# A change to a kernel

A Trainium2 kernel in raw Bass. Each change is traced through the code before it is run; then its result is given, and at the end why.

## The inputs

The reference program's inputs, by name, type and shape:

~~~text
L0_attn_a_x: float32 [1, 2048, 128]
L0_attn_a_W_K: float32 [16, 64, 128]
L0_attn_a_W_Q: float32 [16, 64, 128]
L0_attn_a_W_V: float32 [16, 64, 128]
L0_attn_a_W_O: float32 [128, 1024]
L0_attn_b_w_qkv: float32 [384, 128]
L0_attn_b_b_qkv: float32 [384]
L0_attn_b_w_out: float32 [128, 128]
L0_attn_b_b_out: float32 [128]
L0_ffn_w_red: float32 [128, 16]
L0_ffn_wg: float32 [8, 16]
L0_ffn_w1: float32 [8, 128, 512]
L0_ffn_b1: float32 [8, 512]
L0_ffn_w2: float32 [8, 512, 128]
L0_ffn_b2: float32 [8, 128]
~~~

## The kernel

This version passes the check below. Parts that the changes do not touch are left out, as marked.

~~~python
from contextlib import ExitStack
import concourse.bass as bass
from concourse import mybir
F32 = mybir.dt.float32
F32R = mybir.dt.float32r
BF16 = mybir.dt.bfloat16
I32 = mybir.dt.int32
U32 = mybir.dt.uint32
ALU = mybir.AluOpType
ACT = mybir.ActivationFunctionType
AX = mybir.AxisListType
P = 128
BANK = 512
MASKED = -1e30
LN_EPS = 1e-5
class Shapes:
    def __init__(self, x, w_k, w_g, w_1):
        self.T, self.D = x.shape[1], x.shape[2]
        self.H, self.DH = w_k.shape[0], w_k.shape[1]
        self.NT = self.T // P
        self.NC = self.T // BANK
        self.TPC = BANK // P
        self.PAIRS = self.H * self.DH // P
        self.HL = 16
        self.E, self.GD = w_g.shape
        self.FCH = w_1.shape[2] // P
        self.SLOTS = -(-(self.NT + self.E - 1) // 4) * 4
def make_identity(pool, tile, done, ready):
    pool.memset(tile, 0.0).then_inc(done, 1)
    pool.wait_ge(done, 1)
    pool.affine_select(out=tile, in_=tile, compare_op=ALU.not_equal, fill=1.0, base=0,
                       pattern=[[-1, P]], channel_multiplier=1).then_inc(ready, 1)
def attention(nc, shp, keep, x_in, w_k, w_q, w_v, w_o, fetch):
# ... lines 34 to 43 stand in the diff
        return row(u) // TPC + 1
    def width(u, c):
        return min(BANK, (row(u) + 1) * P - c * BANK)
# ... lines 47 to 73 stand in the diff
        for w in range(UNITS + 1):
            ns = chunks(w) if w < UNITS else 0
            ne = chunks(w - 1) if w else 0
            opens = w % 4 == 1 and w > 4
            fill = []
            if opens:
                j = w // 4 - 1
                lens = [max(chunks(u) if u < UNITS else 0, chunks(u - 1)) for u in range(w, w + 4)]
                items = back_of(j)
                fill = [rest[:2], rest[2:3], rest[3:4], rest[4:]] if len(rest) > 2 else [rest]
                if j < STEPS - 2 and chunks(4 * (j + 2)) == NC:
                    items, rest = items[:-LATE], items[-LATE:]
# ... lines 86 to 109 stand in the diff
        def sb(name, shape, dt=F32):
            return ctx.enter_context(nc.sbuf_tensor("at_" + name, shape, dt))
        sems = []
        def sem(name):
            sems.append(nc.alloc_semaphore("at_" + name))
# ... lines 115 to 186 stand in the diff
                pool.memset(maskb[:, :], 0.0).then_inc(s_c2, 1)
# ... lines 188 to 194 stand in the diff
                        last = pool.tensor_copy(fix[:, :], wT[n][:, bass.ds(pair, 1), :].rearrange("d a f -> d (a f)"))
                    last.then_inc(s_wfix, 1)
                projection_weights(0)
                with pool.Fori(0, PAIRS - 1) as pair:
                    pool.wait_ge(s_proj, N_PJ * (pair + 1))
                    projection_weights(pair + 1)
            @block.vector
            def _(dve):
                dve.wait_ge(s_xin, 16)
# ... lines 204 to 206 left out
                    dve.wait_ge(s_stat, t + 1)
                    dve.bn_aggr(mv[:, t, :], stats[:, t, :]).then_inc(s_aggr, 1)
                dve.wait_ge(s_std, 1)
                dve.reciprocal(rstd[:, :], rstd[:, :]).then_inc(s_rstd, 1)
                dve.wait_ge(s_rstd, 1)
                for t in range(NT):
                    dve.tensor_scalar(xn[:, t, :], x[:, t, :], mv[:, t, 0:1], rstd[:, t:t + 1],
                                      ALU.subtract, ALU.mult).then_inc(s_xn, 1)
                def run(items, pair, made):
# ... lines 216 to 258 stand in the diff
                            dve.wait_ge(s_acc2, STEPS * pair + j + 2)
                            for t in (2 * j, 2 * j + 1):
                                last = dve.bn_stats(stats[:, t, :], x[:, t, :])
                            last.then_inc(s_stat, 1)
                            dve.wait_ge(s_stat, NT + j + 1)
# ... lines 264 to 280 stand in the diff
                with dve.Fori(0, PAIRS - 1) as pair:
                    run(order, pair, pair + 1)
                run(last_order, PAIRS - 1, PAIRS)
            @block.scalar
            def _(act):
                act.wait_ge(s_aggr, NT)
                act.activation(rstd[:, :], mv[:, :, 1], ACT.Sqrt, bias=keep["eps"][:, 0:1]).then_inc(s_std, 1)
# ... lines 288 to 337 stand in the diff
                            last.then_inc(s_hi, 1)
# ... lines 339 to 347 stand in the diff
                run(last_order, PAIRS - 1, PAIRS)
            @block.tensor
            def _(pe):
                pe.wait_ge(s_const, 3)
# ... lines 352 to 368 stand in the diff
                    if before is None:
                        before, made = max(same), made - 1
                    if before >= V_FIRST:
                        pe.wait_ge(s_v, N_V * made + before - V_FIRST + 1)
# ... lines 373 to 436 stand in the diff
                                free_bank(N_SC + i, pair, made)
                            pe.matmul(ring[(N_SC + i) % RING][:, :], (wk_fix, wq_fix)[kind][:, :], xnT[:, c * BANK:(c + 1) * BANK],
                                      start=True, stop=True).then_inc(s_proj, 1)
                        elif it[0] == "vproject":
                            m = it[1]
                            free_bank(V_FIRST + m, pair, made)
                            bank = ring[BANKS[V_FIRST + m]]
                            wv = wT["v"][:, bass.ds(made, 1), :].rearrange("d a f -> d (a f)")
                            for b in range(TPC):
                                t = m * TPC + b
                                last = pe.matmul(bank[:, b * P:(b + 1) * P], xnT[:, t * P:(t + 1) * P], wv, start=True, stop=True)
                            last.then_inc(s_vproj, 1)
                run(opening, 0, 0, True)
                with pe.Fori(0, PAIRS - 1) as pair:
                    run(order, pair, pair + 1, False)
                run(last_order, PAIRS - 1, PAIRS, False)
        nc.clear_and_free_semaphores(sems)
        nc.all_engine_barrier()
def layernorm_steps(keep, shp, stats, mv, rstd, s_stat, s_aggr, s_std, s_rstd):
    x = keep["x"]
    def on_vector(dve):
# ... lines 458 to 463 left out
        dve.reciprocal(rstd[:, :], rstd[:, :]).then_inc(s_rstd, 1)
        dve.wait_ge(s_rstd, 1)
    def on_scalar(act):
        act.wait_ge(s_aggr, shp.NT)
        act.activation(rstd[:, :], mv[:, :, 1], ACT.Sqrt, bias=keep["eps"][:, 0:1]).then_inc(s_std, 1)
    return on_vector, on_scalar
def skewed(eng, tiles, ring, offsets, emit):
    deepest = max(offsets.values())
    head = -(-(deepest + ring) // ring) * ring
    def peeled(steps):
        for n in steps:
            for stage, off in offsets.items():
                if 0 <= n - off < tiles:
# ... lines 477 to 485 left out
def ffn(nc, shp, keep, tag, w_red, w_g, scratch_in, scratch_out, has_stats, out=None):
    T, D, NT, NC, TPC = shp.T, shp.D, shp.NT, shp.NC, shp.TPC
    E, GD, FCH, SLOTS = shp.E, shp.GD, shp.FCH, shp.SLOTS
    x, ident, wall = keep["x"], keep["ident"], keep["wall"]
# ... lines 490 to 492 left out
    with ExitStack() as ctx:
        def sb(name, shape, dt=F32):
            return ctx.enter_context(nc.sbuf_tensor(tag + name, shape, dt))
        sems = []
        def sem(name):
            sems.append(nc.alloc_semaphore(tag + name))
            return sems[-1]
        ps = [ctx.enter_context(nc.psum_tensor(f"{tag}ps{i}", [P, BANK], F32)) for i in range(8)]
        stats, rstd, mv = sb("stats", [P, NT, 6]), sb("rstd", [P, NT]), keep["mv"]
        xn, xnT = sb("xn", [P, NT, D + 1]), sb("xnT", [D, T])
# ... lines 503 to 510 left out
        over, tiles, ends, starts = sb("over", [P, E, NT]), sb("tiles", [P, E]), sb("ends", [P, E]), sb("starts", [P, E])
# ... lines 512 to 520 left out
        s_stat, s_aggr, s_std, s_rstd = sem("s_stat"), sem("s_aggr"), sem("s_std"), sem("s_rstd")
        s_gin, s_xn, s_xnTp, s_xnT = sem("s_gin"), sem("s_xn"), sem("s_xnTp"), sem("s_xnT")
        s_wg, s_wgsq, s_wgn, s_wgTp, s_wgT = sem("s_wg"), sem("s_wgsq"), sem("s_wgn"), sem("s_wgTp"), sem("s_wgT")
        s_gateP, s_gate, s_lg, s_sub, s_ex = sem("s_gateP"), sem("s_gate"), sem("s_lg"), sem("s_sub"), sem("s_ex")
        s_hot, s_rank, s_chain, s_pos, s_slot = sem("s_hot"), sem("s_rank"), sem("s_chain"), sem("s_pos"), sem("s_slot")
        s_ids, s_ready, s_scat, s_wgr, s_sum, s_out = sem("s_ids"), sem("s_ready"), sem("s_scat"), sem("s_wgr"), sem("s_sum"), sem("s_out")
        s_xs = [sem(f"s_xs{k}") for k in range(U)]
        s_xsTp, s_xsT, s_w, s_h, s_gelu, s_y, s_ys = (sem(n) for n in ("s_xsTp", "s_xsT", "s_w", "s_h", "s_gelu", "s_y", "s_ys"))
        s_store = [sem(f"s_store{k}") for k in range(U)]
        s_got = [sem(f"s_got{c}") for c in range(NC)]
# ... lines 531 to 537 left out
        with nc.Block() as block:
            @block.sync
            def _(sp):
                sp.dma_start(wred[:, :], w_red).then_inc(s_gin, 16)
                sp.dma_start(wg[:, :], w_g).then_inc(s_wg, 16)
                sp.wait_ge(s_scat, 16 * NT)
                def emit(stage, turn, c):
                    s, k = U * turn + c, c % U
                    if static_tile(turn, c) is None or c >= U:
                        sp.wait_ge(s_xsT, s - U + 1)
                    sp.dma_start(xs[k][:, :], scratch_in[bass.ds(s * P, P), :]).then_inc(s_xs[k], 16)
                skewed(sp, SLOTS, U, {"load": 0}, emit)
                for k in range(U):
                    sp.wait_ge(s_store[k], 16 * (SLOTS // U))
                by_chunk = [ap.rearrange("(c t p) d -> c p t d", p=P, t=TPC) for ap in [scratch_out[0:T, :]] + ([] if out is None else [out])]
                for c in range(NC):
                    sp.dma_start(got[:, c * TPC:(c + 1) * TPC, :], by_chunk[0][c]).then_inc(s_got[c], 16)
# ... lines 555 to 560 left out
            def _(pool):
# ... lines 562 to 576 left out
            def _(dve):
# ... lines 578 to 599 left out
                def statistics(c):
                    rows = range(c * TPC, (c + 1) * TPC)
# ... lines 602 to 608 left out
                for c in range(NC):
                    if not has_stats and c + 1 < NC:
                        statistics(c + 1)
                    rows = slice(c * TPC, (c + 1) * TPC)
# ... lines 613 to 674 left out
            def _(act):
                for c in range(NC):
                    if not has_stats:
                        act.wait_ge(s_aggr, (c + 1) * TPC)
                    rows = slice(c * TPC, (c + 1) * TPC)
# ... lines 680 to 688 left out
                def emit(stage, turn, c):
# ... lines 690 to 692 left out
                    for f in range(FCH):
                        last = act.activation(hT[k][:, f, :], ps[2 + c % 2][:, f * P:(f + 1) * P], ACT.Gelu,
                                              bias=wfix[k][:, B1.start + f:B1.start + f + 1])
# ... lines 696 to 698 left out
            def _(pe):
# ... lines 700 to 749 left out
def linear_attention(nc, shp, keep, w_qkv, b_qkv, w_out, b_out):
    D, NT = shp.D, shp.NT
# ... lines 752 to 756 left out
    x, ident = keep["x"], keep["ident"]
    with ExitStack() as ctx:
        def sb(name, shape, dt=F32):
            return ctx.enter_context(nc.sbuf_tensor("li_" + name, shape, dt))
# ... lines 761 to 763 left out
        def sem(name):
            sems.append(nc.alloc_semaphore("li_" + name))
            return sems[-1]
        sums_ps = ctx.enter_context(nc.psum_tensor("li_sums", [P, 3 * BANK], F32))
        xT_ps, z_ps, qT_ps, st_ps, y_ps = (ctx.enter_context(nc.psum_tensor("li_" + n, [P, BANK], F32))
# ... lines 769 to 779 left out
        xn, xT = pair("xn", [P, D]), pair("xT", [D, P])
# ... lines 781 to 787 left out
        s_c, s_const, s_init = sem("s_c"), sem("s_const"), sem("s_init")
        s_stat, s_aggr, s_std, s_rstd = sem("s_stat"), sem("s_aggr"), sem("s_std"), sem("s_rstd")
        s_wTp, s_wT, s_dcopy = sem("s_wTp"), sem("s_wT"), sem("s_dcopy")
        s_xn, s_xTp, s_xT, s_z, s_neg, s_ex, s_v, s_qk = (sem(n) for n in ("s_xn", "s_xTp", "s_xT", "s_z", "s_neg", "s_ex", "s_v", "s_qk"))
# ... lines 792 to 798 left out
        with nc.Block() as block:
            @block.sync
            def _(sp):
# ... lines 802 to 806 left out
            def _(pool):
# ... lines 808 to 823 left out
                def emit(stage, turn, c):
                    t, k = U * turn + c, c % U
                    if stage == "bias":
                        pool.wait_ge(s_xn, t + 1)
                        rows = x[:, bass.ds(t, 1), :].rearrange("p a d -> p (a d)")
# ... lines 829 to 844 left out
            def _(dve):
                ln_vector(dve)
                dve.wait_ge(s_const, 2 * U + 3)
                def emit(stage, turn, c):
                    t, k = U * turn + c, c % U
                    if stage == "norm":
                        rows = x[:, bass.ds(t, 1), :].rearrange("p a d -> p (a d)")
                        mean = mv[:, bass.ds(t, 1), 0:1].rearrange("p a b -> p (a b)")
                        dve.tensor_scalar(xn[k][:, :], rows, mean, rstd[:, bass.ds(t, 1)], ALU.subtract, ALU.mult).then_inc(s_xn, 1)
                    elif stage == "y":
                        dve.wait_ge(s_out, t + 1)
                        dve.wait_ge(s_xb, t + 1)
                        rows = x[:, bass.ds(t, 1), :].rearrange("p a d -> p (a d)")
# ... lines 858 to 879 left out
            def _(act):
# ... lines 881 to 908 left out
            def _(pe):
# ... lines 910 to 963 left out
def prepare(nc, shp, keep, f_w1, f_b1, f_w2, f_b2, scratch_ins):
    E, FCH, D, NT, SLOTS = shp.E, shp.FCH, shp.D, shp.NT, shp.SLOTS
# ... lines 966 to 968 left out
    with nc.Block() as block:
        @block.vector
        def _(dve):
# ... lines 972 to 978 left out
        def _(pool):
# ... lines 980 to 992 left out
    def fetch(sp):
        sp.wait_ge(s_z, 2)
        for scratch in scratch_ins:
            rows = scratch.rearrange("(s p) d -> p s d", p=P)
# ... lines 997 to 1007 left out
def bass_hybrid_layers(nc, a_x, w_k, w_q, w_v, w_o, b_wqkv, b_bqkv, b_wout, b_bout,
                       f_wred, f_wg, f_w1, f_b1, f_w2, f_b2, out):
    shp = Shapes(a_x, w_k, f_wg, f_w1)
    NT, D, E = shp.NT, shp.D, shp.E
# ... lines 1012 to 1014 left out
    with ExitStack() as ctx:
        def sb(name, shape, dt=F32):
            return ctx.enter_context(nc.sbuf_tensor(name, shape, dt))
        keep = {
            "x": sb("x", [P, NT, D]), "ident": sb("ident", [P, P]), "eps": sb("eps", [P, 1]), "zeros": sb("zeros", [P, D]),
            "wall": sb("wall", [P, E, 2 * hid + shp.FCH + D]),
            "wall_cols": (slice(0, hid), slice(hid, 2 * hid), slice(2 * hid, 2 * hid + shp.FCH),
                          slice(2 * hid + shp.FCH, 2 * hid + shp.FCH + D)),
            "restart": sb("restart", [P, E, NT]), "full": sb("full", [P, E, NT]), "prio": sb("prio", [P, NT, E]),
            "slots": sb("slots", [1, shp.SLOTS, E]), "unused": sb("unused", [P, shp.SLOTS], U32), "mv": sb("mv", [P, NT, 2]), "ones8": sb("ones8", [P, E]),
            "before": sb("before", [P, P], BF16), "all": sb("all", [P, P], BF16),
        }
        for n in ("s_z", "s_c", "s_scratch", "s_wall"):
            keep[n] = ctx.enter_context(nc.semaphore(n))
# ... lines 1029 to 1037 left out
def kernel(**inputs):
# ... lines 1039 to 1044 left out
    for name in _INS:
        a = _np.ascontiguousarray(inputs[name])
        arrays[f"in_{name}_dram"] = a
        args.append(nc.dram_tensor(f"in_{name}_dram", a.shape, _mybir.dt.from_np(a.dtype), kind="ExternalInput").ap())
    for i, (shape, dtype) in enumerate(_OUTS):
        dt = _mybir.dt.from_np(_np.dtype(dtype))
        args.append(nc.dram_tensor(f"out_{i}_dram", shape, dt, kind="ExternalOutput").ap())
# ... lines 1052 to 1055 left out
~~~

## The check

Each version is built for the chip and then run in the instruction-level simulator with its race detector on. The run must end, and the outputs must be finite and agree with the reference within bounds. A version can fail by a data race, a semaphore race, a deadlock, NaN or inf, wrong values, a read of memory that it has not written, or a refusal by the build. The simulator fills memory that was never written with NaN and refuses most reads of bytes that still belong to an earlier tile.

## Change 1, to the kernel above

~~~diff
--- before.py
+++ after.py
@@ -34,10 +34,9 @@
     T, D, DH, NT, NC, TPC, PAIRS = shp.T, shp.D, shp.DH, shp.NT, shp.NC, shp.TPC, shp.PAIRS
     x, ident = keep["x"], keep["ident"]
     SCALE = float(DH) ** -0.5
-    RING = 5
+    RING, BACK_RING = 4, 2
     STEPS = NT // 2
     UNITS = 4 * STEPS
-    SLOTS = 8
     def row(u):
         return u // 4 * 2 + u % 4 // 2
     def chunks(u):
@@ -47,27 +46,26 @@
     first_chunk = [sum(chunks(b) for b in range(u)) for u in range(UNITS + 1)]
     N_SC = first_chunk[UNITS]
     first_group = [j * (j + 1) // 2 for j in range(STEPS + 1)]
-    N_GR = first_group[STEPS]
-    N_PJ = 2 * NC
+    N_KEY = 2 * first_group[STEPS]
+    K_PART, Q_PART = 0, 1
+    PROJECT = [(Q_PART, c) for c in range(NC - 1)] + [(K_PART, c) for c in range(NC)] + [(Q_PART, NC - 1)]
+    N_PJ = len(PROJECT)
     N_V = NC
     V_FIRST = N_SC + N_PJ
     V_BANKS = [RING - 2, RING - 1] * (N_V // 2)
     BANKS = [use % RING for use in range(V_FIRST)] + V_BANKS
+    def key_group(j, h, g):
+        return 2 * (first_group[j] + g) + h
     def back_of(j):
         items = []
         for g in range(j + 1):
-            items += [("turn", j, 0, g), ("turn", j, 1, g)]
+            items += [("keys", j, 0, g), ("keys", j, 1, g)]
             if g:
                 items += [("value", j, g - 1, 0), ("value", j, g - 1, 1)]
         return items + [("value", j, j, 0), ("value", j, j, 1), ("leave", j)]
     def spread(items, weights):
         ends = [round(len(items) * sum(weights[:i]) / sum(weights)) for i in range(len(weights) + 1)]
         return [items[a:b] for a, b in zip(ends, ends[1:])]
-    def slot_weights(n, opens):
-        w = [1] * n
-        return [0] * ((n + 1) // 2) + w[(n + 1) // 2:] if opens and n > 1 else w
-    def exp_slot(c, ne):
-        return max(c - 1, 0)
     LATE = 4
     def issue_order(projections):
         order, rest = [], []
@@ -86,24 +84,26 @@
                 else:
                     rest = []
                 rest = rest + [("out", j), ("add", j)]
-                dealt = spread(items, [v for i, n in enumerate(lens) for v in slot_weights(n, i == 0)])
+                dealt = spread(items, [v for i, n in enumerate(lens)
+                                       for v in ([0] * ((n + 1) // 2) + [1] * (n // 2) if i == 0 and n > 1 else [1] * n)])
             for k in range(max(ns, ne)):
                 if k < ns:
                     order.append(("score", w, k))
-                if opens and k == 0:
-                    order.append(("sums", j))
                 order += fill.pop(0) if fill else []
                 order += dealt.pop(0) if w > 4 else []
-                order += [("exp", w - 1, c) for c in range(ne) if exp_slot(c, ne) == k]
         j = STEPS - 1
         if not projections:
-            order += [("sums", j), ("out", j - 1), ("add", j - 1)] + back_of(j) + [("out", j), ("add", j)]
+            order += [("out", j - 1), ("add", j - 1)] + back_of(j) + [("out", j), ("add", j)]
             return [it for item in order for it in ([item, ("stats", item[1])] if item[0] == "add" else [item])]
-        order += [("project", 0), ("sums", j), ("project", 1), ("out", j - 1), ("add", j - 1), ("low", 0)]
-        for i, items in enumerate(spread(back_of(j), [1] * (N_PJ - 2))):
-            order += [("project", i + 2)] + items + [("low", i + 1)]
+        order += [("project", 0), ("project", 1), ("low", 0), ("out", j - 1), ("add", j - 1), ("project", 2), ("low", 1)]
+        made = NC - 1
+        for item in back_of(j):
+            order.append(item)
+            if item[0] == "keys" and item[2] == 1 and item[3] % (TPC // 2) == TPC // 2 - 1:
+                order += [("project", made), ("low", made - 1)]
+                made += 1
         values = [("vproject", m) for m in range(N_V)]
-        return order + values[:1] + [("low", N_PJ - 1)] + values[1:2] + [("out", j), ("add", j)] + values[2:]
+        return order + [("project", made), ("low", made - 1)] + values[:1] + [("low", made)] + values[1:2] + [("out", j), ("add", j)] + values[2:]
     order, last_order = issue_order(True), issue_order(False)
     opening = [(step, i) for i in range(N_PJ) for step in ("project", "low")] + [("vproject", m) for m in range(N_V)]
     with ExitStack() as ctx:
@@ -115,72 +115,83 @@
             return sems[-1]
         ps = [ctx.enter_context(nc.psum_tensor(f"at_ps{i}", [P, BANK], F32)) for i in range(8)]
         ring = ps[:RING]
-        turn_ps = ps[RING:RING + 2]
-        z_ps = ps[RING + 2][:, 0:2 * P]
-        o_ps = [ps[RING + 2][:, 2 * D:4 * D], ps[RING + 2][:, 0:2 * D]]
+        back_ps = ps[RING:RING + BACK_RING]
+        VH = DH + 1
+        z_ps = [bank[0:VH, 0:2 * P] for bank in ps[6:8]]
+        o_ps = [[bank[:, i * (BANK // 2):i * (BANK // 2) + D + 1] for i in range(2)] for bank in ps[6:8]]
         stats = sb("stats", [P, NT, 6])
         mv = keep["mv"]
         rstd = sb("rstd", [P, NT])
+        xn = sb("xn", [P, NT, D])
         xnT = sb("xnT", [D, T])
+        wnat = {n: sb("wnat_" + n, [P, PAIRS, P]) for n in "qkv"}
+        wnat_o = sb("wnat_o", [P, PAIRS * P])
         wT = {n: sb("wT_" + n, [P, PAIRS, P]) for n in "qkv"}
-        wo_bd = sb("wo_bd", [P, PAIRS, 2, D])
+        wo1 = sb("wo1", [VH, PAIRS, 2, D + 1])
         wq_fix, wk_fix = sb("wq_fix", [D, P]), sb("wk_fix", [D, P])
         k_st = [sb(f"k_st{h}", [P, T], F32R) for h in range(2)]
-        q_parts = [sb(f"q_parts{h}", [P, 2, T], F32R) for h in range(2)]
-        q_hi, q_lo = ([q[:, i, :] for q in q_parts] for i in range(2))
-        v = sb("v", [P, NT, P])
-        prob = [[sb(f"prob{k}{i}", [P, T - P * (i < 2)]) for i in range(4)] for k in range(2)]
-        wnat = {n: prob[0][i][:, 0:PAIRS * P].rearrange("p (a f) -> p a f", f=P) for i, n in enumerate("qkv")}
-        wnat_o = prob[0][3][:, 0:PAIRS * P]
-        xn = prob[1][2][:, 0:NT * D].rearrange("p (t d) -> p t d", d=D)
+        q_hi = [sb(f"q_hi{h}", [P, T], F32R) for h in range(2)]
+        k_one = [sb(f"k_one{h}", [P, T], F32R) for h in range(2)]
+        q_max = [sb(f"q_max{h}", [P, T], F32R) for h in range(2)]
+        max_row = [DH, 0]
+        v = sb("v", [P, NT, 2, VH])
         probT = [[sb(f"probT{h}{k}", [P, BANK]) for k in range(2)] for h in range(2)]
-        zT = [sb(f"zT{k}", [P, 2 * P]) for k in range(2)]
-        cmax = sb("cmax", [P, SLOTS, NC])
-        nmax = sb("nmax", [P, SLOTS])
-        esum = sb("esum", [P, 2, 4, NC])
-        rsum, rinv = sb("rsum", [P, 2, 4]), sb("rinv", [P, 2, 4])
+        zT = [sb(f"zT{k}", [VH, 2, 2 * P]) for k in range(2)]
+        cmax = sb("cmax", [P, 4, NC])
+        nmax = sb("nmax", [P, 2, 2, 2], F32R)
+        rinv = sb("rinv", [P, 2, 2])
         identb = sb("identb", [P, P], BF16)
         maskb = sb("maskb", [P, P], BF16)
         s_xin, s_win = sem("s_xin"), [sem(f"s_win{i}") for i in range(4)]
-        s_c0, s_c1, s_c2, s_const = sem("s_c0"), sem("s_c1"), sem("s_c2"), sem("s_const")
+        s_c0, s_c1, s_c2, s_const, s_fill = sem("s_c0"), sem("s_c1"), sem("s_c2"), sem("s_const"), sem("s_fill")
         s_stat, s_aggr, s_std, s_rstd, s_xn = (sem(n) for n in ("s_stat", "s_aggr", "s_std", "s_rstd", "s_xn"))
         s_setT, s_setcp = sem("s_setT"), sem("s_setcp")
         s_wfix = sem("s_wfix")
-        s_dup = [sem(f"s_dup{c}") for c in range(NC)]
+        s_copies = [sem(f"s_copies{c}") for c in range(NC)]
         s_proj, s_hi, s_lo = sem("s_proj"), sem("s_hi"), sem("s_lo")
         s_vproj, s_v = sem("s_vproj"), sem("s_v")
-        s_score, s_cmax, s_nmax, s_exp = sem("s_score"), sem("s_cmax"), sem("s_nmax"), sem("s_exp")
-        s_turn = [sem(f"s_turn{h}") for h in range(2)]
-        s_probT = [sem(f"s_probT{h}") for h in range(2)]
+        s_score, s_cmax, s_nmax = sem("s_score"), sem("s_cmax"), sem("s_nmax")
+        s_max = [sem(f"s_max{k}") for k in range(2)]
+        s_keys, s_exp = sem("s_keys"), sem("s_exp")
         s_z, s_zT, s_o = sem("s_z"), sem("s_zT"), sem("s_o")
-        s_rsum, s_rinv, s_acc1, s_acc2 = sem("s_rsum"), sem("s_rinv"), sem("s_acc1"), sem("s_acc2")
-        N_SET = 4 * PAIRS // TPC + NC
+        s_rinv, s_acc1, s_acc2 = sem("s_rinv"), sem("s_acc1"), sem("s_acc2")
+        N_FILL = 4 + 2 * 3
+        N_SET = 3 * PAIRS // TPC + 2 * PAIRS // TPC + NC
         FIRST_MANY = next(u for u in range(UNITS) if chunks(u) > 1)
-        N_CMAX = N_SC - first_chunk[FIRST_MANY]
-        FIRST_SUMS = FIRST_MANY // 4
-        N_RSUM = STEPS - FIRST_SUMS
+        N_MANY = UNITS - FIRST_MANY
         with nc.Block() as block:
             @block.sync
             def _(sp):
                 sp.dma_start(x[:, :, :], x_in[0].rearrange("(t p) d -> p t d", p=P)).then_inc(s_xin, 16)
                 for i, (n, w) in enumerate((("q", w_q), ("k", w_k), ("v", w_v))):
-                    sp.dma_start(wnat[n], w.rearrange("h f d -> (h f) d").rearrange("(a p) d -> p a d", p=P)).then_inc(s_win[i], 16)
-                sp.dma_start(wnat_o, w_o).then_inc(s_win[3], 16)
-                def second_copies(made):
-                    for c in range(NC):
-                        cols = slice(c * BANK, (c + 1) * BANK)
-                        sp.wait_ge(s_lo, N_PJ * made + NC + c + 1)
-                        for h in range(2):
-                            here, there = slice(DH * h, DH * (h + 1)), slice(DH * (1 - h), DH * (2 - h))
-                            sp.dma_start(q_parts[h][there, :, cols].bitcast(F32), q_parts[h][here, :, cols].bitcast(F32)).then_inc(s_dup[c], 16)
-                second_copies(0)
+                    sp.dma_start(wnat[n][:, :, :], w.rearrange("h f d -> (h f) d").rearrange("(a p) d -> p a d", p=P)).then_inc(s_win[i], 16)
+                sp.dma_start(wnat_o[:, :], w_o).then_inc(s_win[3], 16)
+                def second_copy(c, made):
+                    cols = slice(c * BANK, (c + 1) * BANK)
+                    sp.wait_ge(s_hi, N_PJ * made + PROJECT.index((Q_PART, c)) + 1)
+                    for h in range(2):
+                        here, there = slice(DH * h, DH * (h + 1)), slice(DH * (1 - h), DH * (2 - h))
+                        sp.dma_start(q_hi[h][there, cols].bitcast(F32), q_hi[h][here, cols].bitcast(F32)).then_inc(s_copies[c], 16)
+                def maxima(pair):
+                    for u in range(UNITS):
+                        j, h, i = u // 4, u % 2, u % 4 // 2
+                        if chunks(u) == 1:
+                            sp.wait_ge(s_cmax, N_SC * pair + first_chunk[u + 1])
+                        else:
+                            sp.wait_ge(s_nmax, N_MANY * pair + u + 1 - FIRST_MANY)
+                        sp.dma_start(q_max[h][max_row[h]:max_row[h] + 1, row(u) * P:(row(u) + 1) * P].bitcast(F32),
+                                     nmax[:, j % 2, h, i:i + 1].bitcast(F32)).then_inc(s_max[j % 2], 16)
+                for c in range(NC):
+                    second_copy(c, 0)
                 fetch(sp)
                 with sp.Fori(0, PAIRS - 1) as pair:
-                    second_copies(pair + 1)
+                    maxima(pair)
+                    for c in range(NC):
+                        second_copy(c, pair + 1)
+                maxima(PAIRS - 1)
             @block.gpsimd
             def _(pool):
-                pool.sem_inc(s_probT[0], 1)
-                pool.sem_inc(s_probT[1], 1)
+                pool.sem_inc(s_exp, BACK_RING)
                 pool.sem_inc(s_acc2, 1)
                 make_identity(pool, ident[:, :], s_c0, s_const)
                 make_identity(pool, identb[:, :], s_c1, s_const)
@@ -188,7 +199,16 @@
                 pool.wait_ge(s_c2, 1)
                 pool.affine_select(out=maskb[:, :], in_=maskb[:, :], compare_op=ALU.is_ge, fill=MASKED, base=0,
                                    pattern=[[-1, P]], channel_multiplier=1).then_inc(s_const, 1)
-                pool.memset(wo_bd[:, :, :, :], 0.0).then_inc(s_const, 1)
+                fills = [(wo1[DH:VH, :, :, 0:D], 0.0), (wo1[DH:VH, :, :, D:D + 1], 1.0), (wo1[0:DH, :, :, D:D + 1], 0.0),
+                         (v[:, :, :, DH:VH], 1.0)]
+                for h in range(2):
+                    there = slice(DH * (1 - h), DH * (2 - h))
+                    fills += [(q_max[h][there, :].bitcast(F32), 0.0), (k_one[h][there, :].bitcast(F32), 0.0),
+                              (k_one[h][max_row[h]:max_row[h] + 1, :].bitcast(F32), 1.0)]
+                pool.wait_ge(s_const, 3)
+                for i, (to, value) in enumerate(fills):
+                    pool.memset(to, value).then_inc(s_fill, 1)
+                    pool.wait_ge(s_fill, i + 1)
                 pool.wait_ge(s_setcp, N_SET - NC)
                 def projection_weights(pair):
                     for fix, n in ((wk_fix, "k"), (wq_fix, "q")):
@@ -216,43 +236,32 @@
                     for it in items:
                         if it[0] == "score":
                             _, u, c = it
-                            k = first_chunk[u] + c
+                            j, h, i, k = u // 4, u % 2, u % 4 // 2, first_chunk[u] + c
                             bank = ring[k % RING][:, 0:width(u, c)]
+                            if j >= 2 and u % 4 == 0 and c == 0:
+                                dve.wait_ge(s_max[j % 2], 64 * (STEPS // 2 * pair + j // 2))
                             dve.wait_ge(s_score, N_SC * pair + k + 1)
                             if chunks(u) == 1:
-                                dve.tensor_reduce(nmax[:, u % SLOTS:u % SLOTS + 1], bank, AX.X, ALU.max, negate=True).then_inc(s_nmax, 1)
+                                dve.tensor_reduce(nmax[:, j % 2, h, i:i + 1], bank, AX.X, ALU.max, negate=True).then_inc(s_cmax, 1)
                                 continue
-                            dve.tensor_reduce(cmax[:, u % SLOTS, c:c + 1], bank, AX.X, ALU.max).then_inc(s_cmax, 1)
+                            dve.tensor_reduce(cmax[:, u % 4, c:c + 1], bank, AX.X, ALU.max).then_inc(s_cmax, 1)
                             if c == chunks(u) - 1:
-                                dve.wait_ge(s_cmax, N_CMAX * pair + k + 1 - first_chunk[FIRST_MANY])
-                                dve.tensor_reduce(nmax[:, u % SLOTS:u % SLOTS + 1], cmax[:, u % SLOTS, 0:c + 1], AX.X, ALU.max,
+                                dve.wait_ge(s_cmax, N_SC * pair + k + 1)
+                                dve.tensor_reduce(nmax[:, j % 2, h, i:i + 1], cmax[:, u % 4, 0:c + 1], AX.X, ALU.max,
                                                   negate=True).then_inc(s_nmax, 1)
-                        elif it[0] == "turn" and it[2] == 1:
-                            _, j, h, g = it
-                            n, w = first_group[j] + g, (4 if g < j else 3) * P
-                            dve.wait_ge(s_turn[1], N_GR * pair + n + 1)
-                            dve.tensor_copy(probT[1][n % 2][:, 0:w], turn_ps[1][:, 0:w]).then_inc(s_probT[1], 1)
-                        elif it[0] == "sums":
-                            j = it[1]
-                            n, k = chunks(4 * j), j % 2
-                            dve.wait_ge(s_exp, N_SC * pair + first_chunk[4 * j + 4])
-                            if n == 1:
-                                dve.reciprocal(rinv[:, k, :].unsqueeze(2), esum[:, k, :, 0:1]).then_inc(s_rinv, 1)
-                                continue
-                            dve.tensor_reduce(rsum[:, k, :], esum[:, k, :, 0:n], AX.X, ALU.add).then_inc(s_rsum, 1)
-                            dve.wait_ge(s_rsum, N_RSUM * pair + j + 1 - FIRST_SUMS)
-                            dve.reciprocal(rinv[:, k, :], rsum[:, k, :]).then_inc(s_rinv, 1)
                         elif it[0] == "add":
                             j = it[1]
-                            dve.wait_ge(s_rinv, STEPS * pair + j + 1)
                             dve.wait_ge(s_o, STEPS * pair + j + 1)
+                            for h in range(2):
+                                sums = ps[6 + h][:, :].rearrange("p (i c) -> p i c", i=2)[:, :, D:D + 1]
+                                dve.reciprocal(rinv[:, h, :].unsqueeze(2), sums).then_inc(s_rinv, 1)
+                            dve.wait_ge(s_rinv, 2 * (STEPS * pair + j + 1))
                             for h, done in enumerate((s_acc1, s_acc2)):
                                 if h:
                                     dve.wait_ge(s_acc1, STEPS * pair + j + 1)
                                 for i in range(2):
-                                    last = dve.scalar_tensor_tensor(x[:, 2 * j + i, :], o_ps[i][:, h * D:(h + 1) * D],
-                                                                    rinv[:, j % 2, 2 * i + h:2 * i + h + 1], x[:, 2 * j + i, :],
-                                                                    ALU.mult, ALU.add)
+                                    last = dve.scalar_tensor_tensor(x[:, 2 * j + i, :], o_ps[h][i][:, 0:D], rinv[:, h, i:i + 1],
+                                                                    x[:, 2 * j + i, :], ALU.mult, ALU.add)
                                 last.then_inc(done, 1)
                         elif it[0] == "stats":
                             j = it[1]
@@ -264,17 +273,17 @@
                             for t in (2 * j, 2 * j + 1):
                                 dve.bn_aggr(mv[:, t, :], stats[:, t, :])
                         elif it[0] == "low":
-                            kind, c = divmod(it[1], NC)
+                            kind, c = PROJECT[it[1]]
                             cols = slice(c * BANK, (c + 1) * BANK)
                             bank = ring[(N_SC + it[1]) % RING]
                             dve.wait_ge(s_hi, N_PJ * made + it[1] + 1)
                             for h in range(2):
                                 here, there = slice(DH * h, DH * (h + 1)), slice(DH * (1 - h), DH * (2 - h))
-                                if kind == 0:
+                                if kind == K_PART:
                                     last = dve.tensor_tensor(k_st[h][there, cols], bank[here, :],
                                                              k_st[h][here, cols].bitcast(F32), ALU.subtract)
                                     continue
-                                last = dve.scalar_tensor_tensor(q_lo[h][here, cols], bank[here, :], SCALE,
+                                last = dve.scalar_tensor_tensor(q_max[h][here, cols], bank[here, :], SCALE,
                                                                 q_hi[h][here, cols].bitcast(F32), ALU.mult, ALU.subtract)
                             last.then_inc(s_lo, 1)
                 run(opening, 0, 0)
@@ -288,50 +297,40 @@
                 W_GROUPS = PAIRS // TPC
                 dst = [wT[n][:, TPC * i:TPC * (i + 1), :] for n in "qkv" for i in range(W_GROUPS)]
                 dst = [d.rearrange("p a f -> p (a f)") for d in dst]
-                act.wait_ge(s_const, 4)
                 for i in range(N_SET):
                     act.wait_ge(s_setT, i + 1)
                     if i < 3 * W_GROUPS:
                         last = act.activation(dst[i], ps[i % 8][:, :], ACT.Copy)
-                    elif i < 4 * W_GROUPS:
-                        pairs = slice(TPC * (i - 3 * W_GROUPS), TPC * (i - 3 * W_GROUPS + 1))
-                        for h in range(2):
-                            rows = slice(DH * h, DH * (h + 1))
-                            last = act.activation(wo_bd[rows, pairs, h, :],
-                                                  ps[i % 8][rows, :].rearrange("p (a d) -> p a d", d=D), ACT.Copy)
+                    elif i < 5 * W_GROUPS:
+                        a = (i - 3 * W_GROUPS) * TPC // 2
+                        last = act.activation(wo1[0:DH, a:a + TPC // 2, :, 0:D],
+                                              ps[i % 8][0:DH, :].rearrange("p (a h d) -> p a h d", h=2, d=D), ACT.Copy)
                     else:
-                        c = i - 4 * W_GROUPS
+                        c = i - 5 * W_GROUPS
                         last = act.activation(xnT[:, c * BANK:(c + 1) * BANK], ps[i % 8][:, :], ACT.Copy)
                     last.then_inc(s_setcp, 1)
                 def run(items, pair, made):
                     for it in items:
-                        if it[0] == "exp":
-                            _, u, c = it
-                            j, h, k, w = u // 4, u % 2, first_chunk[u] + c, width(u, c)
-                            if c == 0:
-                                act.wait_ge(s_nmax, UNITS * pair + u + 1)
-                                if j >= 2 and u % 4 < 2:
-                                    act.wait_ge(s_turn[h], N_GR * pair + first_group[j - 1])
-                            act.activation(prob[j % 2][u % 4][:, c * BANK:c * BANK + w], ring[k % RING][:, 0:w], ACT.Exp,
-                                           bias=nmax[:, u % SLOTS:u % SLOTS + 1],
-                                           accum_out=esum[:, j % 2, u % 4, c:c + 1]).then_inc(s_exp, 1)
-                        elif it[0] == "turn" and it[2] == 0:
+                        if it[0] == "keys":
                             _, j, h, g = it
-                            n, w = first_group[j] + g, (4 if g < j else 3) * P
-                            act.wait_ge(s_turn[0], N_GR * pair + n + 1)
-                            act.activation(probT[0][n % 2][:, 0:w], turn_ps[0][:, 0:w], ACT.Copy).then_inc(s_probT[0], 1)
+                            n, w = key_group(j, h, g), (4 if g < j else 3) * P
+                            act.wait_ge(s_keys, N_KEY * pair + n + 1)
+                            act.activation(probT[h][n // 2 % 2][:, 0:w], back_ps[n % BACK_RING][:, 0:w], ACT.Exp).then_inc(s_exp, 1)
                         elif it[0] == "leave":
                             j = it[1]
                             act.wait_ge(s_z, STEPS * pair + j + 1)
-                            act.activation(zT[j % 2][:, :], z_ps, ACT.Copy).then_inc(s_zT, 1)
+                            for h in range(2):
+                                last = act.activation(zT[j % 2][:, h, :], z_ps[h], ACT.Copy)
+                            last.then_inc(s_zT, 1)
                         elif it[0] == "project":
-                            kind, c = divmod(it[1], NC)
+                            kind, c = PROJECT[it[1]]
                             cols = slice(c * BANK, (c + 1) * BANK)
                             bank = ring[(N_SC + it[1]) % RING]
                             act.wait_ge(s_proj, N_PJ * made + it[1] + 1)
                             for h in range(2):
-                                here, there = slice(DH * h, DH * (h + 1)), slice(DH * (1 - h), DH * (2 - h))
-                                if kind == 0:
+                                here = slice(DH * h, DH * (h + 1))
+                                if kind == K_PART:
+                                    act.activation(k_one[h][here, cols], bank[here, :], ACT.Copy)
                                     last = act.activation(k_st[h][here, cols], bank[here, :], ACT.Copy)
                                     continue
                                 last = act.activation(q_hi[h][here, cols], bank[here, :], ACT.Copy, scale=SCALE)
@@ -339,9 +338,9 @@
                         elif it[0] == "vproject":
                             m = it[1]
                             act.wait_ge(s_vproj, N_V * made + m + 1)
-                            act.activation(v[:, TPC * m:TPC * (m + 1), :].rearrange("p t f -> p (t f)"),
-                                           ring[BANKS[V_FIRST + m]][:, :], ACT.Copy).then_inc(s_v, 1)
-                act.activation(zT[0][:, 0:1], keep["eps"][:, 0:1], ACT.Exp)
+                            act.activation(v[:, TPC * m:TPC * (m + 1), :, 0:DH],
+                                           ring[BANKS[V_FIRST + m]][:, :].rearrange("p (t h f) -> p t h f", h=2, f=DH), ACT.Copy).then_inc(s_v, 1)
+                act.activation(zT[0][:, 0, 0:1], keep["eps"][0:VH, 0:1], ACT.Exp)
                 run(opening, 0, 0)
                 with act.Fori(0, PAIRS - 1) as pair:
                     run(order, pair, pair + 1)
@@ -352,17 +351,18 @@
                 src = []
                 for i, n in enumerate("qkv"):
                     src += [(s_win[i], 16, wnat[n][:, a, :]) for a in range(PAIRS)]
-                src += [(s_win[3], 16, wnat_o[:, a * P:(a + 1) * P]) for a in range(PAIRS)]
+                src += [(s_win[3], 16, wnat_o[:, a * DH:(a + 1) * DH]) for a in range(2 * PAIRS)]
                 src += [(s_xn, t + 1, xn[:, t, :]) for t in range(NT)]
                 for i, (ready, count, tile) in enumerate(src):
                     grp, k = divmod(i, TPC)
                     if k == 0 and grp >= 8:
                         pe.wait_ge(s_setcp, grp - 7)
                     pe.wait_ge(ready, count)
-                    last = pe.transpose(ps[grp % 8][:, k * P:(k + 1) * P], tile, ident[:, :])
+                    last = pe.transpose(ps[grp % 8][0:tile.shape[1], k * P:(k + 1) * P], tile, ident[:, :])
                     if k == TPC - 1:
                         last.then_inc(s_setT, 1)
                 pe.wait_ge(s_setcp, N_SET)
+                pe.wait_ge(s_fill, N_FILL)
                 def free_bank(use, pair, made):
                     same = [u for u in range(len(BANKS)) if BANKS[u] == BANKS[use]]
                     before = max([u for u in same if u < use], default=None)
@@ -373,64 +373,73 @@
                     elif before >= N_SC:
                         pe.wait_ge(s_lo, N_PJ * made + before - N_SC + 1)
                     else:
-                        pe.wait_ge(s_exp, N_SC * pair + before + 1)
+                        pe.wait_ge(s_cmax, N_SC * pair + before + 1)
                 def run(items, pair, made, first):
                     for it in items:
                         if it[0] == "score":
                             _, u, c = it
                             r, h = row(u), u % 2
                             if r % TPC == 0 and u % 4 == 0:
-                                pe.wait_ge(s_lo, N_PJ * (made - 1) + r // TPC + 1)
-                                pe.wait_ge(s_dup[r // TPC], 32 * made)
+                                seen = r // TPC
+                                last_made = max(PROJECT.index((K_PART, seen)), PROJECT.index((Q_PART, seen)))
+                                pe.wait_ge(s_lo, N_PJ * (made - 1) + last_made + 1)
+                                pe.wait_ge(s_copies[seen], 32 * made)
                             k, w = first_chunk[u] + c, width(u, c)
                             free_bank(k, pair, made)
                             bank = ring[k % RING]
-                            keys = k_st[h][:, c * BANK:c * BANK + w]
-                            pe.matmul(bank[:, 0:w], q_hi[h][:, r * P:(r + 1) * P], keys, start=True, stop=False)
-                            if c == chunks(u) - 1:
-                                pe.matmul(bank[:, w - P:w], identb[:, :], maskb[:, :], start=False, stop=False)
-                            last = pe.matmul(bank[:, 0:w], q_lo[h][:, r * P:(r + 1) * P], keys, start=False, stop=True)
+                            diagonal = c == chunks(u) - 1
+                            last = pe.matmul(bank[:, 0:w], q_hi[h][:, r * P:(r + 1) * P], k_st[h][:, c * BANK:c * BANK + w],
+                                             start=True, stop=not diagonal)
+                            if diagonal:
+                                last = pe.matmul(bank[:, w - P:w], identb[:, :], maskb[:, :], start=False, stop=True)
                             last.then_inc(s_score, 1)
-                        elif it[0] == "turn":
+                        elif it[0] == "keys":
                             _, j, h, g = it
-                            n = first_group[j] + g
-                            if g == 0:
-                                pe.wait_ge(s_exp, N_SC * pair + first_chunk[4 * j + 3 + h])
-                            pe.wait_ge(s_probT[h], N_GR * pair + n + 1)
-                            tiles = [(t, i) for t in (2 * g, 2 * g + 1) for i in range(2) if t <= 2 * j + i]
-                            for b, (t, i) in enumerate(tiles):
-                                last = pe.transpose(turn_ps[h][:, b * P:(b + 1) * P],
-                                                    prob[j % 2][2 * i + h][:, t * P:(t + 1) * P], ident[:, :])
-                            last.then_inc(s_turn[h], 1)
+                            n = key_group(j, h, g)
+                            if g == 0 and h == 0:
+                                pe.wait_ge(s_max[j % 2], 64 * (STEPS // 2 * pair + j // 2 + 1))
+                            pe.wait_ge(s_exp, N_KEY * pair + n + 1)
+                            bank = back_ps[n % BACK_RING]
+                            for b in range(2):
+                                t = 2 * g + b
+                                keys = slice(t * P, (t + 1) * P)
+                                skip = max(t - 2 * j, 0)
+                                queries = slice((2 * j + skip) * P, (2 * j + 2) * P)
+                                at, w = 2 * P * b, (2 - skip) * P
+                                pe.matmul(bank[:, at:at + w], k_st[h][:, keys], q_hi[h][:, queries], start=True, stop=False)
+                                if t >= 2 * j:
+                                    pe.matmul(bank[:, at:at + P], maskb[:, :], identb[:, :], start=False, stop=False)
+                                last = pe.matmul(bank[:, at:at + w], k_one[h][:, keys], q_max[h][:, queries], start=False, stop=True)
+                            last.then_inc(s_keys, 1)
                         elif it[0] == "value":
                             _, j, g, b = it
-                            n, t = first_group[j] + g, 2 * g + b
+                            t = 2 * g + b
                             if b == 0:
                                 if j == 0:
                                     pe.wait_ge(s_v, N_V * made)
                                 if g == 0:
                                     pe.wait_ge(s_acc2, STEPS * pair + j + 1)
-                                for h in range(2):
-                                    pe.wait_ge(s_probT[h], N_GR * pair + n + 2)
+                                pe.wait_ge(s_exp, N_KEY * pair + key_group(j, 1, g) + 1 + BACK_RING)
                             last_tile = t == 2 * j + 1
                             to, w = (P, P) if last_tile else (0, 2 * P)
                             for h in range(2):
-                                rows = slice(DH * h, DH * (h + 1))
-                                last = pe.matmul(z_ps[rows, to:to + w], v[:, t, rows], probT[h][n % 2][:, 2 * P * b:2 * P * b + w],
+                                last = pe.matmul(z_ps[h][:, to:to + w], v[:, t, h, :],
+                                                 probT[h][key_group(j, h, g) // 2 % 2][:, 2 * P * b:2 * P * b + w],
                                                  start=t == 0, stop=last_tile)
                             if last_tile:
                                 last.then_inc(s_z, 1)
                         elif it[0] == "out":
                             j = it[1]
                             pe.wait_ge(s_zT, STEPS * pair + j + 1)
-                            for i in range(2):
-                                last = pe.matmul(o_ps[i], zT[j % 2][:, i * P:(i + 1) * P],
-                                                 wo_bd[:, bass.ds(pair, 1), :, :].rearrange("f a h d -> f (a h d)"),
-                                                 start=True, stop=True)
+                            for h in range(2):
+                                for i in range(2):
+                                    last = pe.matmul(o_ps[h][i], zT[j % 2][:, h, i * P:(i + 1) * P],
+                                                     wo1[:, bass.ds(pair, 1), h, :].rearrange("f a d -> f (a d)"),
+                                                     start=True, stop=True)
                             last.then_inc(s_o, 1)
                         elif it[0] == "project":
                             i = it[1]
-                            kind, c = divmod(i, NC)
+                            kind, c = PROJECT[i]
                             if i == 0:
                                 pe.wait_ge(s_wfix, made + 1)
                             if not first or i >= RING:
~~~

### Trace

1. The hunks, in order.
- Constants: ring 5 to 4 banks, `BACK_RING` 2, `N_KEY`, `PROJECT` order, `key_group`.
- Issue order: "exp", "turn", "sums" go; "keys" comes; K projections are placed between the last step's keys.
- Buffers: `prob`, `esum`, `q_parts`, `wo_bd` go; `k_one`, `q_max`, `wo1`, `v` with 65 columns, `nmax` in F32R come. Banks 0-3 ring, 4-5 `back_ps`, 6-7 `z_ps`/`o_ps`.
- Sync queue: `second_copy` on `s_copies`, `maxima` on `s_max`.
- Pool: ten fills on `s_fill`, `s_exp` primed by 2.
- Vector: maxima, reciprocals, `low` into `q_max`.
- Scalar: set-up copies, exp of "keys", `leave`, projections, V.
- Tensor: `free_bank` on `s_cmax`, scores, keys, values, out.

2. Sizes. The old `z_ps` 0:2P and `o_ps` 2D:4D shared a 512-column bank, so D = 128. The code `order += [("project", 0), ("project", 1), ... ("project", 2)...]; made = NC - 1` needs NC = 4; then T = 2048, NT = 16, STEPS = 8, UNITS = 32. Chunks are 1 for rows 0-3 up to 4 for rows 12-15, so N_SC = 80, N_KEY = 72, N_PJ = 8, FIRST_MANY = 8.

3. Ring. Is bank numbering stable over pairs? 80 % 4 = 0, so project i uses bank i % 4 and V uses 2, 3, 2, 3. A score waits `s_cmax >= N_SC * pair + before + 1`, and every chunk, single or not, increments `s_cmax`. First score on bank 0 of a pair follows project 4 and waits `s_lo` 5; bank 2 follows V use 2 and waits `s_v` 3. Project 4 waits low 0, project 6 waits low 2, and both lows precede in the order. V 0 follows project 6 and waits low 6, issued before it. Each wait has an earlier producer.

4. Key banks. `key_group` gives n with n % 2 = h, so bank 4 + h. PE waits `s_exp >= 72 * pair + n + 1`, primed with 2: group n needs exps 0..n-2, exactly the bank's last user. n = 0 needs 1, which only the pool can give. Values wait n + 3 for h = 1, so both halves' exps are done.

5. `probT[h][n // 2 % 2]`: can group m overwrite data that value m-2 still reads? `back_of` places value g-1 after keys g, so keys m follow value m-2 on PE, and exp m waits `s_keys`. At step edges `LATE = 4` defers the last values for j = 4, 5. The next step's opening unit has weights [0,0,1,1]; `fill` gives two values at k = 0, one at k = 1, leave at k = 2, out/add at k = 3, each before `dealt`. Step 5 deals 21 items over weight 14: two keys at k = 2, none of them a value. Step 6 deals 29 over 14, again two keys. The first value of the new step, which waits `s_acc2`, comes after "out". No cycle and no overwrite.

6. Keys arithmetic. For t < 2j two blocks of 256 columns; for t = 2j, 256 with the mask on its first 128; for t = 2j + 1, 128 at column 256. Width 384 matches `3 * P`. `maskb` as stationary with the identity gives the transposed mask, right for key-by-query layout. The second block's `start=True` clears the bank's bits, but the first block's group has ended; the Trainium skill's PSUM page says bits, not data, are cleared.

7. `q_max` rows. For h = 0, rows 0-63 hold the low part of Q, 64 the negated maximum, 65-127 zero; h = 1 mirrors it with row 0. `k_one` has the K copy, a one row and zeros. All fills precede PE's `wait_ge(s_fill, 10)`, and 4 + 6 = 10 memsets. The low writes `[here]` never touch the other half. Sum is q_hi·(k_hi+k_lo) + q_lo·k_hi - max. The maximum omits q_lo, which cancels in the normalisation.

8. `s_max`. Four DMAs of 16 per step on `s_max[j % 2]`; PE waits `64 * (4 * pair + j // 2 + 1)`. Can step j+2's DMAs fill the count early? They need step j+2's maxima, and Vector waits `64 * (4 * pair + j // 2)` before writing them, where its j is two on: all of the earlier step landed. For j = 0, 1 of the next pair no such wait stands; there Vector waits `s_score`, issued by PE after keys 6 and 7 waited their `s_max`. The reads of `nmax` are therefore ordered.

9. The column-to-row DMA: `nmax[:, j % 2, h, i:i + 1]` is [128, 1], the destination [1, 128]. Counts are equal, and each side's partitions come from dim 0, so the addresses are legal. Whether the builder wants equal shapes is not shown by a printed line; it remains a risk. The F32R output of `tensor_reduce` with max is four bytes wide and is no additive accumulation.

10. `cmax[:, u % 4]` had eight slots. Unit u+4 overwrites what unit u's second reduction reads on the same engine. Vector's queue is strict FIFO and it later waits its own `s_cmax` from instructions behind that reduction, so the read is past before the write.

11. Next-pair overwrites. Projects 0-2 are Q chunks 0-2, issued after step 6's keys; step 7's keys read only Q columns 1792-2047, in chunk 3, projected last. K chunk c is projected after `keys` with h = 1 and g = 2c + 1, which ends its tiles 4c..4c+3. `k_st`, `k_one` and `q_max` writes on Scalar and Vector wait `s_proj`/`s_hi`, behind those matmuls. `second_copy` waits the index of (Q, c) in `s_hi`, and scores wait `s_copies` 32 * made and the later of the K and Q lows.

12. Banks 6 and 7. `z_ps[h]` is [65, 256]; `leave` copies both, "out" waits `s_zT` and writes at 0 and 256, 129 columns each. Column 128 is the sum: `v`'s ones column, then `wo1[DH:VH, ..., D:D+1]` of 1. Reciprocals read after `s_o`, two increments per add match `2 * (...)`. The next value with g = 0 waits `s_acc2`. `rinv` is rewritten only after a later `s_o`, behind that wait.

13. Set-up. Output-weight tiles of 64 columns transpose to 64 rows; 2·PAIRS/4 groups match `N_SET` and the `(a h d)` copy of two pairs. The removed `s_const` 4 belonged to `wo_bd`; the `wo1` fills and copies touch disjoint bytes. Space shrinks: `prob` released 63.5 KiB, while the extra stacks, `xn`, weights and `zT` add less.

14. Weighing. No count fails and every reused buffer has a wait. The riskiest new access is the `maxima` DMA into `q_max`, ordered by `s_max` at 64 per step. The residual doubt is the build's view of the [128, 1] to [1, 128] copy and of F32R producers. The forecast is a pass.

Verdict before the run: it passes the check (chance of passing: 72 in 100).

### Result

The version passed the check.

## Why change 1 passed

A near version failed with a data race:

~~~text
RaceCondition: Serialization hazard (Pool instruction with Q7 core 4 writing SBUF partitions 64-79 then Pool instruction with Q7 core 0 writing SBUF partitions 64-79): the earlier instruction is Pool instruction #18 and engine Pool is only synchronized with Pool instructions through #17 when the current instruction issues; two Q7 cores both reading, or both writing, the same 16 SBUF partitions at the same time can corrupt data and hang the Pool engine (seen on trn2 hardware). Make the Pool engine wait for the earlier instruction's completion before it issues the current one.
Earlier instruction:
[cut]
~~~

From that version to this one (the hunks that bear on the fault; 3 others are left out):

~~~diff
--- before.py
+++ after.py
@@ -144,5 +144,5 @@
         maskb = sb("maskb", [P, P], BF16)
         s_xin, s_win = sem("s_xin"), [sem(f"s_win{i}") for i in range(4)]
-        s_c0, s_c1, s_c2, s_const = sem("s_c0"), sem("s_c1"), sem("s_c2"), sem("s_const")
+        s_c0, s_c1, s_c2, s_const, s_fill = sem("s_c0"), sem("s_c1"), sem("s_c2"), sem("s_const"), sem("s_fill")
         s_stat, s_aggr, s_std, s_rstd, s_xn = (sem(n) for n in ("s_stat", "s_aggr", "s_std", "s_rstd", "s_xn"))
         s_setT, s_setcp = sem("s_setT"), sem("s_setcp")
@@ -199,15 +200,14 @@
                 pool.affine_select(out=maskb[:, :], in_=maskb[:, :], compare_op=ALU.is_ge, fill=MASKED, base=0,
                                    pattern=[[-1, P]], channel_multiplier=1).then_inc(s_const, 1)
-                pool.memset(wo1[DH:VH, :, :, 0:D], 0.0)
-                pool.memset(wo1[DH:VH, :, :, D:D + 1], 1.0)
-                pool.memset(wo1[0:DH, :, :, D:D + 1], 0.0)
-                pool.memset(v[:, :, :, DH:VH], 1.0)
+                fills = [(wo1[DH:VH, :, :, 0:D], 0.0), (wo1[DH:VH, :, :, D:D + 1], 1.0), (wo1[0:DH, :, :, D:D + 1], 0.0),
+                         (v[:, :, :, DH:VH], 1.0)]
                 for h in range(2):
                     there = slice(DH * (1 - h), DH * (2 - h))
-                    pool.memset(q_max[h][there, :].bitcast(F32), 0.0)
-                    pool.memset(k_one[h][there, :].bitcast(F32), 0.0).then_inc(s_c2, 1)
-                    pool.wait_ge(s_c2, h + 2)
-                    last = pool.memset(k_one[h][max_row[h]:max_row[h] + 1, :].bitcast(F32), 1.0)
-                last.then_inc(s_const, 1)
+                    fills += [(q_max[h][there, :].bitcast(F32), 0.0), (k_one[h][there, :].bitcast(F32), 0.0),
+                              (k_one[h][max_row[h]:max_row[h] + 1, :].bitcast(F32), 1.0)]
+                pool.wait_ge(s_const, 3)
+                for i, (to, value) in enumerate(fills):
+                    pool.memset(to, value).then_inc(s_fill, 1)
+                    pool.wait_ge(s_fill, i + 1)
                 pool.wait_ge(s_setcp, N_SET - NC)
                 def projection_weights(pair):
~~~

The place that could most easily break is the run of Pool fills, because their operands start at different partitions. Q7 cores are counted from an operand's start partition. `maskb[:, :]` and `v[:, :, :, DH:VH]` start at 0, so core 4 writes partitions 64-79. `wo1[DH:VH, ...]` and, for h = 0, `q_max[h][there, :]` start at 64, so core 0 writes there.

The near version issued the `wo1` memsets right after the `maskb` `affine_select`, with no wait. Its message names core 4 and then core 0, with Pool synchronized only through #17. The pair is likely that `affine_select` (#18) and the first `wo1` memset, since `pool.wait_ge(s_c2, 1)` had just covered the instruction before it. The `v` to `q_max` pair was also unordered there.

Here `pool.wait_ge(s_const, 3)` orders the first pair, and `pool.wait_ge(s_fill, i + 1)` after each memset orders the rest. The rule on two cores writing the same 16 partitions comes from the message. The Trainium skill's GPSIMD page adds that consecutive Pool instructions are no barrier between cores.

In the kernel before the change, the memset of `wo_bd` followed the same `affine_select`, but both started at partition 0, so each core kept its own partitions. The passing version on a chip is not run.

The trace in hindsight. The forecast was right, but the decisive place was not argued. Step 7 counted the ten fills only against PE's `wait_ge(s_fill, 10)`; no step asked whether one Pool memset waits for the one before it. Steps 3 to 5, 8, 11 and 12 support the pass on the other reused buffers.

Step 13 is false in "`prob` released 63.5 KiB": 2 × (1920 + 1920 + 2048 + 2048) × 4 is 63488 bytes, or 62 KiB. Its space comparison also leaned on `PAIRS`, whose value the step does not work out. Step 2's D was inferred from printed slices, and its NC, and from that T, from the printed issue order.

The result settles step 9's open doubt: the build accepts the [128, 1] to [1, 128] copy and the F32R maxima.

To carry over. When a change adds Pool memsets whose operands start at different partitions, map the Q7 cores from each start. Where two cores both write the same 16 partitions, look for what makes the Pool engine wait for the earlier instruction's completion before it issues the later one.
